# A change to a kernel

A Trainium2 kernel in Tile for eight cores. Each change is traced through the code before it is run; then its result is given, and at the end why.

## The kernel

This version passes the check below.

~~~python
import ml_dtypes
import numpy as np
import concourse.bass as bass
from concourse import mybir
BF = mybir.dt.bfloat16
F32 = mybir.dt.float32
I8 = mybir.dt.int8
F16 = mybir.dt.float16
F32R = mybir.dt.float32r
ALU = mybir.AluOpType
ACT = mybir.ActivationFunctionType
AX = mybir.AxisListType
ALLC = ("core_a", "core_b", "hbm")
GROUPS = [list(range(8))]
def input_shard_spec():
    return {
        "x": (ALLC, None, None, None),
        "L0_ffn_w_gate": (ALLC, None),
        "L0_ffn_w_up": (ALLC, None),
        "L0_ffn_w_down": (ALLC, None),
    }
def _consts():
    S = np.zeros((256, 128), np.float32)
    sc = np.zeros((256,), np.float32)
    low = np.zeros((256,), np.float32)
    for base, lvl, high in ((0, 1, 0), (64, 1, 1), (128, 2, 0), (160, 2, 1), (192, 3, 0), (224, 3, 1)):
        w = 1 << lvl
        for i in range(128 // w):
            S[base + i, i * w:(i + 1) * w] = 1.0
            if high:
                S[base + i, i * w + w // 2:(i + 1) * w] = -1.0
            sc[base + i] = 2.0 ** -lvl
            low[base + i] = 1 - high
    c1 = (S * sc[:, None]).T
    salh = np.zeros((128, 2, 256), np.float32)
    sb = np.zeros((128, 2, 128), np.float32)
    for l in range(2):
        s = S[l * 128:(l + 1) * 128]
        lo = low[l * 128:(l + 1) * 128][:, None]
        salh[:, l, :128] = s * lo
        salh[:, l, 128:] = s * (1 - lo)
        sb[:, l] = s
    mask = np.zeros((128, 208), np.float32)
    sel = np.zeros((128, 4, 9), np.float32)
    for p in range(128):
        q = p % 32
        mask[p, q * 3:q * 3 + 3] = 2
        if p < 64 or q < 16:
            mask[p, 96 + q * 3:96 + q * 3 + 3] = 4 if p < 64 else 8
        if 64 <= p < 80:
            mask[p, 192 + p - 64] = 8
        blk = p // 32
        if p >= 64:
            sel[p, 0, 1] = 1
        sel[p, 1, 0 if p < 64 else 2] = 1
        if blk in (1, 3):
            sel[p, 2, 4] = 1
        if blk == 2:
            sel[p, 2, 6] = 1
        sel[p, 3, 3 if blk in (0, 2) else 5] = 1
    bsel = np.zeros((128, 128), np.float32)
    bsel[0, :] = 1
    bsel[1, :64] = 1
    bsel[2, 64:] = 1
    c2 = np.concatenate([salh.reshape(128, 512), sb.reshape(128, 256), mask, np.eye(128, dtype=np.float32), sel.reshape(128, 36), bsel], axis=1)
    return c1.astype(ml_dtypes.bfloat16), c2.astype(np.float16)
def kernel(tc, ins, outs):
    nc = tc.nc
    out = outs[0]
    x = ins["x"]
    c1_np, c2_np = _consts()
    def I(n):
        h = ins[n]
        return h[tuple(slice(None) for _ in h.shape)]
    c1_d = nc.inline_tensor(c1_np, name="haar_fwd")
    c2_d = nc.inline_tensor(c2_np, name="haar_inv")
    id_d = nc.inline_tensor(np.eye(128, dtype=np.float32), name="ident_f32")
    V, A, P, T = nc.vector, nc.scalar, nc.gpsimd, nc.tensor
    with tc.sbuf_pool(name="sb", bufs=1) as sb, tc.psum_pool(name="ps", bufs=1) as ps, tc.manual_schedule():
        def st(shape, dt=F32, name=None):
            return sb.tile(shape, dt, name=name)
        def bank(k, dt=F32, shape=(128, 512), name=None):
            return ps.tile(list(shape), dt, tag=f"bank{k}", name=name or f"bank{k}")
        zz = st([128, 512], BF, "zz")
        V.memset(zz[:], 0.0)
        junk = bank(7, name="junk")
        def fill(n):
            for _ in range(n):
                T.matmul(junk[:], lhsT=zz[:, 0:128], rhs=zz[:], start=True, stop=True, skip_group_check=True)
        X = st([128, 2, 256], BF, "X")
        nc.sync.dma_start(out=X[:], in_=x[0, :, :, 0].rearrange("(r p) c -> p r c", p=128))
        ST = st([128, 256], BF, "ST")
        nc.sync.dma_start(out=ST[:], in_=c1_d[:, :])
        W1 = st([128, 2, 2, 2, 64, 3], BF, "W1")
        W23 = st([128, 768], BF, "W23")
        Wa = st([128, 2, 2, 16], BF, "Wa")
        nhalf = st([128, 1], F32, "nhalf")
        V.memset(nhalf[:], -0.5)
        V.memset(W1[0:64, :, 0], 0.0)
        P.memset(W23[:], 0.0)
        V.memset(Wa[:], 0.0)
        W2 = W23[0:64, :].rearrange("p (R h C n j) -> p R h C n j", R=2, h=2, C=2, j=3)
        W3 = W23[64:128, 0:384].rearrange("p (R h C n j) -> p R h C n j", R=2, h=2, C=2, j=3)
        d3 = I("L0_tok_Wd3").rearrange("(b R i C n) j -> b i R (C n j)", b=3, R=2, i=64, C=2)
        d2 = I("L0_tok_Wd2").rearrange("(b R i C n) j -> b i R (C n j)", b=3, R=2, i=32, C=2)
        d1 = I("L0_tok_Wd1").rearrange("(b R i C n) j -> b i R (C n j)", b=3, R=2, i=16, C=2)
        da = I("L0_tok_Wa").rearrange("(R i C n) o -> i R (C n o)", R=2, i=16, C=2)
        def wdst(w, r0, n, hf):
            return w[r0:r0 + n, :, hf].rearrange("p R C n j -> p R (C n j)")
        C2 = st([128, 512 + 256 + 208 + 128 + 36 + 128], F16, "C2")
        SaLH = C2[:, 0:512]
        Sb = C2[:, 512:768].rearrange("p (l n) -> p l n", l=2)
        maskC = C2[:, 768:976]
        identb = C2[:, 976:1104]
        selC = C2[:, 1104:1140].rearrange("p (k e) -> p k e", k=4)
        bsel = C2[:, 1140:1268]
        brow = st([128, 9], BF, "brow")
        V.memset(brow[:], 0.0)
        V.memset(brow[0:1, 8:9], -1e30)
        Wc = st([128, 256], F32R, "Wc")
        V.memset(Wc[64:128, :].bitcast(F32), 0.0)
        Wg = st([88, 2, 256], BF, "Wg")
        Wdn = st([32, 704], BF, "Wdn")
        clip = st([128, 2], BF, "clip")
        hv = st([64, 3], BF, "hv")
        identf = st([128, 128], F32, "identf")
        Wdb = st([128, 2, 128], F32R, "Wdb")
        Wd = st([128, 2, 256], F32R, "Wd")
        nc.sync.dma_start(out=wdst(W1, 64, 64, 0), in_=d3[0])
        nc.sync.dma_start(out=wdst(W1, 0, 64, 1), in_=d3[1])
        nc.sync.dma_start(out=wdst(W1, 64, 64, 1), in_=d3[2])
        nc.sync.dma_start(out=C2[:], in_=c2_d[:, :])
        nc.sync.dma_start(out=Wg[:, 0, :], in_=I("L0_ffn_w_gate"))
        nc.sync.dma_start(out=Wg[:, 1, :], in_=I("L0_ffn_w_up"))
        nc.sync.dma_start(out=Wdn[:], in_=I("L0_ffn_w_down"))
        nc.sync.dma_start(out=brow[0:1, 0:3], in_=I("L0_tok_bd3").unsqueeze(0))
        nc.sync.dma_start(out=brow[1:2, 3:6], in_=I("L0_tok_bd2").unsqueeze(0))
        nc.sync.dma_start(out=brow[2:3, 3:6], in_=I("L0_tok_bd1").unsqueeze(0))
        nc.sync.dma_start(out=brow[0:1, 6:7], in_=I("L0_tok_ba").unsqueeze(0))
        nc.sync.dma_start(out=clip[:, 0:1], in_=I("L0_ffn_clip_x").unsqueeze(0).to_broadcast([128, 1]))
        nc.sync.dma_start(out=clip[:, 1:2], in_=I("L0_ffn_clip_down").unsqueeze(0).to_broadcast([128, 1]))
        nc.sync.dma_start(out=hv[:, 2:3], in_=I("L0_attn_A").unsqueeze(1))
        nc.sync.dma_start(out=hv[:, 0:1], in_=I("L0_attn_bdelta").unsqueeze(1))
        nc.sync.dma_start(out=hv[:, 1:2], in_=I("L0_attn_bb").unsqueeze(1))
        nc.sync.dma_start(out=identf[:], in_=id_d[:, :])
        for (w, d, q) in ((W2, d2, 32), (W3, d1, 16)):
            P.dma_start(out=wdst(w, 32, q, 0), in_=d[0])
            P.dma_start(out=wdst(w, 0, q, 1), in_=d[1])
            P.dma_start(out=wdst(w, 32, q, 1), in_=d[2])
        P.dma_start(out=Wa[64:80].rearrange("p R C n -> p R (C n)"), in_=da)
        P.dma_start(out=Wdb[:, :, 0:64], in_=I("L0_attn_Wdelta").rearrange("(k p) h -> p k h", p=128))
        P.dma_start(out=Wdb[:, :, 64:128], in_=I("L0_attn_Wb").rearrange("(k p) h -> p k h", p=128))
        P.dma_start(out=Wd[:], in_=I("L0_attn_Wd").rearrange("(k p) d -> p k d", p=128))
        P.dma_start(out=Wc[0:64, :], in_=I("L0_attn_Wc"))
        P.dma_start(out=Wc[64:65, :], in_=I("L0_attn_bc").unsqueeze(0))
        P.dma_start(out=Wc[65:66, :], in_=I("L0_attn_bd").unsqueeze(0))
        ones = st([128, 128], F32, "ones")
        V.memset(ones[:], 1.0)
        half = st([128, 128], F32, "half")
        V.memset(half[:], 0.0)
        V.memset(half[0:64, 0:64], 1.0)
        V.memset(half[64:128, 64:128], 1.0)
        Z23 = st([128, 2, 2, 128], F16, "Z23")
        V.memset(Z23[:], 0.0)
        Z23r = st([128, 2, 2, 128], F32R, "Z23r")
        V.memset(Z23r[:].bitcast(F32), 0.0)
        warm = st([128, 1], F32, "warm")
        A.activation(warm[:], nhalf[:], ACT.Exp)
        STr = st([128, 256], F32R, "STr")
        V.tensor_copy(STr[:], ST[:])
        fill(5)
        Y = st([128, 2, 2, 256], F32R, "Y")
        for C in range(2):
            yp = bank(C, name="yp")
            for R in range(2):
                T.matmul(yp[:, R * 256:(R + 1) * 256], lhsT=X[:, R, C * 128:(C + 1) * 128], rhs=ST[:], start=True, stop=True)
            if C == 0:
                A.copy(Y[:, C].rearrange("p r n -> p (r n)"), yp[:])
            else:
                V.tensor_copy(Y[:, C].rearrange("p r n -> p (r n)"), yp[:])
        fill(2)
        Z1 = st([128, 2, 2, 128], F16, "Z1")
        Z1r = st([128, 2, 2, 128], F32R, "Z1r")
        zp1 = bank(2, name="zp1")
        zp2 = bank(3, name="zp2")
        for C in range(2):
            for R in range(2):
                b = R * 2 + C
                T.matmul(zp1[:, b * 128:(b + 1) * 128], lhsT=Y[:, C, R, 0:128], rhs=STr[:, 0:128], start=True, stop=True)
                T.matmul(zp2[:, b * 128:(b + 1) * 128], lhsT=Y[:, C, R, 128:256], rhs=STr[:, 128:256], start=True, stop=True)
        SaLHr = st([128, 512], F32R, "SaLHr")
        V.tensor_copy(SaLHr[:], SaLH)
        A.copy(Z1[:].rearrange("p r c n -> p (r c n)"), zp1[:])
        A.copy(Z1r[:].rearrange("p r c n -> p (r c n)"), zp1[:])
        zp2v = zp2[:].rearrange("p (r c n) -> p (r c) n", r=2, c=2)
        for z in (Z23, Z23r):
            zv = z[:].rearrange("p r c n -> p (r c) n")
            V.tensor_copy(zv[0:64, :, 0:64], zp2v[0:64, :, 0:64])
            V.tensor_copy(zv[64:128, :, 64:128], zp2v[64:128, :, 64:128])
        fill(2)
        tm = st([128, 208], F32, "tm")
        V.memset(tm[:, 192:208], 0.0)
        tp = bank(4, name="tp")
        for g in range(4):
            gs = slice(32 * g, 32 * g + 32)
            for b in range(4):
                R, C = b // 2, b % 2
                n0 = 32 * (g % 2)
                T.matmul(tp[gs, 0:96], lhsT=Z1[:, R, C, gs], rhs=W1[:, R, g // 2, C, n0:n0 + 32, :].rearrange("p n j -> p (n j)"),
                         start=(b == 0), stop=(b == 3), tile_position=(0, 32 * g), skip_group_check=True)
        U1 = st([128, 4, 256], F32R, "U1")
        U23 = st([128, 4, 256], F32R, "U23")
        def inverse_rows(l, Z, U):
            for h in range(2):
                up = bank((1, 5, 6, 0)[l * 2 + h], name="up")
                for q in range(2):
                    b = 2 * h + q
                    T.matmul(up[:, q * 256:(q + 1) * 256], lhsT=Z[:, b // 2, b % 2, :], rhs=SaLHr[:, l * 256:(l + 1) * 256], start=True, stop=True)
                A.copy(U[:, 2 * h:2 * h + 2].rearrange("p b n -> p (b n)"), up[:])
        inverse_rows(0, Z1r, U1)
        for g in range(4):
            gs = slice(32 * g, 32 * g + 32)
            w = 96 if g < 2 else 48
            for b in range(4):
                R, C = b // 2, b % 2
                o = ((R * 2 + g % 2) * 2 + C) * w
                T.matmul(tp[gs, 96:192], lhsT=Z23[:, R, C, gs], rhs=W23[:, o:o + 96],
                         start=(b == 0), stop=(b == 3), tile_position=(0, 32 * g), skip_group_check=True)
        for b in range(4):
            R, C = b // 2, b % 2
            T.matmul(tp[64:96, 192:208], lhsT=Z23[:, R, C, 64:96], rhs=Wa[:, R, C, :],
                     start=(b == 0), stop=(b == 3), tile_position=(0, 64), skip_group_check=True)
        inverse_rows(1, Z23r, U23)
        V.tensor_tensor(out=tm[:, 0:192], in0=tp[:, 0:192], in1=maskC[:, 0:192], op=ALU.mult)
        V.tensor_tensor(out=tm[64:96, 192:208], in0=tp[64:96, 192:208], in1=maskC[64:96, 192:208], op=ALU.mult)
        rs = st([128, 7], F32, "rs")
        V.tensor_reduce(out=rs[:, 0:6].rearrange("p (l j) -> p l j", l=2), in_=tm[:, 0:192].rearrange("p (l n j) -> p l j n", l=2, j=3), axis=AX.X, op=ALU.add)
        V.tensor_reduce(out=rs[:, 6:7], in_=tm[:, 192:208], axis=AX.X, op=ALU.add)
        wmx = st([88, 2], F32, "wmx")
        V.tensor_reduce(out=wmx[:], in_=Wg[:], axis=AX.X, op=ALU.max, apply_absolute_value=True)
        winv = st([88, 2], F32, "winv")
        V.reciprocal(winv[:], wmx[:])
        lg = bank(5, name="lg")
        T.matmul(lg[:, 0:9], lhsT=bsel, rhs=brow[:], start=True, stop=False, skip_group_check=True)
        T.matmul(lg[:, 0:3], lhsT=ones[:], rhs=rs[:, 0:3], start=False, stop=False, skip_group_check=True)
        T.matmul(lg[:, 3:7], lhsT=half[:], rhs=rs[:, 3:7], start=False, stop=True, skip_group_check=True)
        fill(6)
        cf = st([128, 2], F32, "cf")
        V.tensor_copy(cf[:], clip[:])
        hvf = st([64, 3], F32, "hvf")
        V.tensor_copy(hvf[:], hv[:])
        cge = st([128, 2], F32, "cge")
        P.tensor_scalar(out=cge[:], in0=cf[:], scalar1=0.0, scalar2=None, op0=ALU.is_ge)
        capt = st([64, 256], F32, "capt")
        P.memset(capt[:], 20.0)
        cpos = st([128, 2], F32, "cpos")
        A.activation(cpos[:], cf[:], ACT.Abs)
        ce = st([128, 2], F32, "ce")
        A.activation(ce[:], cpos[:], ACT.Exp, scale=-1.0)
        cd = st([128, 2], F32, "cd")
        P.tensor_scalar(out=cd[:], in0=ce[:], scalar1=1.0, scalar2=None, op0=ALU.add)
        cn = st([128, 2], F32, "cn")
        lgv = lg[:, 0:9].rearrange("p (g s) -> p g s", s=3)
        mx = st([128, 3], F32, "mx")
        V.tensor_reduce(out=mx[:], in_=lgv, axis=AX.X, op=ALU.max)
        dl = st([128, 3, 3], F32, "dl")
        V.tensor_tensor(out=dl[:], in0=lgv, in1=mx[:].unsqueeze(2).to_broadcast([128, 3, 3]), op=ALU.subtract)
        ex = st([128, 3, 3], F32, "ex")
        A.activation(ex[:], dl[:], ACT.Exp)
        apos = st([64, 1], F32, "apos")
        A.activation(apos[:], hvf[:, 2:3], ACT.Softplus)
        sm = st([128, 3], F32, "sm")
        V.tensor_reduce(out=sm[:], in_=ex[:], axis=AX.X, op=ALU.add)
        e4 = st([128, 4, 9], F32, "e4")
        V.tensor_tensor(out=e4[:], in0=ex[:].rearrange("p g s -> p (g s)").unsqueeze(1).to_broadcast([128, 4, 9]), in1=selC, op=ALU.mult)
        sr = st([128, 3], F32, "sr")
        V.reciprocal(sr[:], sm[:])
        w4 = st([128, 4, 9], F32, "w4")
        V.tensor_tensor(out=w4[:].rearrange("p k (g s) -> p k g s", s=3), in0=e4[:].rearrange("p k (g s) -> p k g s", s=3),
                        in1=sr[:].unsqueeze(1).unsqueeze(3).to_broadcast([128, 4, 3, 3]), op=ALU.mult)
        wt = st([128, 4], F32, "wt")
        V.tensor_reduce(out=wt[:], in_=w4[:], axis=AX.X, op=ALU.add)
        WS = []
        for k, l in ((0, 0), (1, 0), (3, 1), (2, 1)):
            w = st([128, 128], F32R, f"WS{k}")
            V.tensor_scalar(out=w[:], in0=Sb[:, l, :], scalar1=wt[:, k:k + 1], scalar2=None, op0=ALU.mult)
            WS.append(w)
        winv127 = st([88, 2], F32, "winv127")
        V.tensor_scalar(out=winv127[:], in0=winv[:], scalar1=127.0, scalar2=None, op0=ALU.mult)
        dmx = st([32, 1], F32, "dmx")
        V.tensor_reduce(out=dmx[:], in_=Wdn[:], axis=AX.X, op=ALU.max, apply_absolute_value=True)
        dinv = st([32, 1], F32, "dinv")
        V.reciprocal(dinv[:], dmx[:])
        V.tensor_scalar(out=dinv[:], in0=dinv[:], scalar1=127.0, scalar2=None, op0=ALU.mult)
        wq = st([88, 2, 256], I8, "wq")
        wdq = st([88, 2, 256], F16, "wdq")
        for g in range(2):
            P.tensor_scalar(out=wq[:, g], in0=Wg[:, g], scalar1=winv127[:, g:g + 1], scalar2=None, op0=ALU.mult)
        for g in range(2):
            P.tensor_scalar(out=wdq[:, g], in0=wq[:, g], scalar1=wmx[:, g:g + 1], scalar2=None, op0=ALU.mult)
        dq = st([32, 704], I8, "dq")
        ddq = st([32, 704], F16, "ddq")
        crec = st([128, 2], F32, "crec")
        V.reciprocal(crec[:], cd[:])
        V.tensor_tensor(out=cn[:], in0=ce[:], in1=cge[:], op=ALU.max)
        sig = st([128, 2], F32, "sig")
        V.scalar_tensor_tensor(out=sig[:], in0=cn[:], scalar=1.0 / 127.0, in1=crec[:], op0=ALU.mult, op1=ALU.mult)
        identS = st([128, 2, 128], F32, "identS")
        A.activation(dq[:], Wdn[:], ACT.Copy, scale=dinv[:])
        for j in range(2):
            A.activation(identS[:, j], identf[:], ACT.Copy, scale=sig[:, j:j + 1])
        V.tensor_scalar(out=ddq[:], in0=dq[:], scalar1=dmx[:], scalar2=None, op0=ALU.mult)
        H = [bank(2, shape=(128, 256), name="H0"), bank(3, shape=(128, 256), name="H1")]
        for R in range(2):
            for i, (U, o) in enumerate(((U1, 0), (U1, 128), (U23, 128), (U23, 0))):
                for C in range(2):
                    T.matmul(H[R][:, C * 128:(C + 1) * 128], lhsT=U[:, R * 2 + C, o:o + 128], rhs=WS[i][:], start=(i == 0 and C == 0), stop=False, skip_group_check=True)
        fill(4)
        wtp = bank(5, F16, (128, 1024), name="wtp")
        for g in range(2):
            for k in range(2):
                T.transpose(wtp[:, (g * 2 + k) * 88:(g * 2 + k + 1) * 88], wdq[:, g, k * 128:(k + 1) * 128], identb[0:88, 0:88])
        for k in range(6):
            n = 128 if k < 5 else 64
            T.transpose(wtp[0:n, 512 + k * 32:512 + (k + 1) * 32], ddq[:, k * 128:k * 128 + n], identb[0:32, 0:32])
        def layernorm(dst, tag):
            mv = st([128, 2, 2], F32, "mv" + tag)
            rstd = st([128, 2], F32, "rstd" + tag)
            ve = st([128, 2], F32, "ve" + tag)
            bs = st([128, 2, 6], F32, "bs" + tag)
            for R in range(2):
                V.bn_stats(bs[:, R], H[R][:])
            for R in range(2):
                V.bn_aggr(mv[:, R, :], bs[:, R])
            for R in range(2):
                V.tensor_scalar(out=ve[:, R:R + 1], in0=mv[:, R, 1:2], scalar1=1e-5, scalar2=None, op0=ALU.add)
                P.tensor_tensor(out=rstd[:, R:R + 1], in0=ve[:, R:R + 1], in1=nhalf[:], op=ALU.pow)
            for R in range(2):
                V.tensor_scalar(out=dst[:, R, :], in0=H[R][:], scalar1=mv[:, R, 0:1], scalar2=rstd[:, R:R + 1], op0=ALU.subtract, op1=ALU.mult)
        GU = st([128, 4, 768], F16, "GU")
        WDN = st([128, 6, 256], F16, "WDN")
        wgT = st([128, 4, 88], F16, "wgT")
        wdT = st([128, 6, 32], F16, "wdT")
        P.memset(wdT[64:128, 5, :], 0.0)
        P.memset(GU[:, :, 704:768], 0.0)
        cs = st([64, 257], F32, "cs")
        P.memset(cs[:, 0:1], 0.0)
        hT = st([128, 256], F32R, "hT")
        P.memset(hT[64:128, :].bitcast(F32), 1.0)
        xn = st([128, 2, 256], F32, "xn")
        layernorm(xn, "a")
        xnT = st([128, 2, 256], F32R, "xnT")
        for R in range(2):
            xp = bank((4, 6)[R], name="xp")
            for k in range(2):
                T.transpose(xp[:, k * 128:(k + 1) * 128], xn[:, R, k * 128:(k + 1) * 128], identf[:])
            A.copy(xnT[:, :, R * 128:(R + 1) * 128], xp[:, 0:256].rearrange("p (k t) -> p k t", k=2))
        V.tensor_copy(wgT[:].rearrange("p a i -> p (a i)"), wtp[:, 0:352])
        V.tensor_copy(wdT[:, 0:5, :].rearrange("p k d -> p (k d)"), wtp[:, 512:672])
        V.tensor_copy(wdT[0:64, 5, :], wtp[0:64, 672:704])
        with tc.collective(replica_groups=GROUPS, shared_outs=[GU[:], WDN[:]], sems=2) as cc:
            i1 = cc.remote_dma_broadcast_einops(GU[:, :, 0:704], wgT[:], remote_sem=cc.sems[0], repeat="R p a i -> S p a (R i)")
            i2 = cc.remote_dma_broadcast_einops(WDN[:], wdT[:], remote_sem=cc.sems[1], repeat="R p k d -> S p k (R d)")
            cc.wait_inc(cc.sems[0], i1, acquire=[GU[:]])
            cc.wait_inc(cc.sems[1], i2, acquire=[WDN[:]])
        fill(2)
        anegs = st([64, 1], F32, "anegs")
        V.tensor_scalar(out=anegs[:], in0=apos[:], scalar1=-1.0, scalar2=None, op0=ALU.mult)
        cap = st([64, 1], F32, "cap")
        V.reciprocal(cap[:], apos[:])
        V.tensor_scalar(out=capt[:], in0=capt[:], scalar1=cap[:], scalar2=None, op0=ALU.mult)
        zd, zB = bank(0, shape=(64, 256), name="zd"), bank(1, shape=(64, 256), name="zB")
        for h, z in enumerate((zd, zB)):
            for k in range(2):
                T.matmul(z[:], lhsT=Wdb[:, k, h * 64:(h + 1) * 64], rhs=xnT[:, k, :], start=(k == 0), stop=(k == 1))
        for R in range(2):
            for k in range(2):
                T.matmul(H[R][:], lhsT=xnT[:, k, R * 128:(R + 1) * 128], rhs=Wd[:, k, :], start=False, stop=False, skip_group_check=True)
        fill(6)
        dt_ = st([64, 256], F32, "delta")
        A.activation(dt_[:], zd[:], ACT.Softplus, bias=hvf[:, 0:1])
        A.activation(warm[0:64, :], dt_[:, 0:1], ACT.Exp)
        V.tensor_tensor_scan(out=cs[:, 1:257], data0=dt_[:], data1=capt[:], initial=0.0, op0=ALU.add, op1=ALU.min)
        df = st([64, 256], F32, "df")
        V.tensor_tensor(out=df[:], in0=cs[:, 1:257], in1=cs[:, 0:256], op=ALU.subtract)
        rr = st([64, 256], F32, "rr")
        A.activation(rr[:], df[:], ACT.Exp, scale=anegs[:])
        bbar = st([64, 256], F32, "bbar")
        V.scalar_tensor_tensor(out=bbar[:], in0=zB[:], scalar=hvf[:, 1:2], in1=dt_[:], op0=ALU.add, op1=ALU.mult)
        V.tensor_tensor_scan(out=hT[0:64, :], data0=bbar[:], data1=rr[:], initial=0.0, op0=ALU.add, op1=ALU.mult)
        for R in range(2):
            T.matmul(H[R][:], lhsT=hT[:, R * 128:(R + 1) * 128], rhs=Wc[:], start=False, stop=True, skip_group_check=True)
        def global_scale(pm, j, tag, bk, nfill, nfill2):
            fill(nfill)
            tpm = bank(bk, name="tpm" + tag)
            T.matmul(tpm[:, 0:128], lhsT=pm[:].to_broadcast([128, 128]), rhs=identS[:, j], start=True, stop=True)
            fill(nfill2)
            g1 = st([128, 1], F32, "g1" + tag)
            V.tensor_reduce(out=g1[:], in_=tpm[:, 0:128], axis=AX.X, op=ALU.max)
            ev = st([128, 8], F32, "ev" + tag)
            with tc.collective(replica_groups=GROUPS, shared_outs=[ev[:]], sems=1) as cc:
                inc = cc.remote_dma_broadcast_einops(ev[:], g1[:], remote_sem=cc.sems[0], repeat="R p c -> S p (R c)")
                cc.wait_inc(cc.sems[0], inc, acquire=[ev[:]])
            s = st([128, 1], F32, "s" + tag)
            V.tensor_reduce(out=s[:], in_=ev[:], axis=AX.X, op=ALU.max)
            inv = st([128, 1], F32, "inv" + tag)
            V.reciprocal(inv[:], s[:])
            s127 = st([128, 1], F32, "s127" + tag)
            V.tensor_scalar(out=s127[:], in0=s[:], scalar1=1.0 / 127.0, scalar2=None, op0=ALU.mult)
            return s127, inv
        fill(7)
        xm = st([128, 2, 256], F32, "xm")
        layernorm(xm, "b")
        h2 = st([128, 2, 256], F32, "h2")
        for R in range(2):
            A.copy(h2[:, R], H[R][:])
        A.activation(warm[:], h2[:, 0, 0:1], ACT.Silu)
        pm2 = st([128, 2], F32, "pm2")
        xt = bank(5, name="xt")
        for R in range(2):
            V.tensor_reduce(out=pm2[:, R:R + 1], in_=xm[:, R], axis=AX.X, op=ALU.max, apply_absolute_value=True)
            for k in range(2):
                T.transpose(xt[:, k * 256 + R * 128:k * 256 + (R + 1) * 128], xm[:, R, k * 128:(k + 1) * 128], identf[:])
        pmx = st([128, 1], F32, "pmx")
        V.tensor_reduce(out=pmx[:], in_=pm2[:], axis=AX.X, op=ALU.max)
        sx, ix = global_scale(pmx, 0, "x", 4, 1, 10)
        xq8 = st([128, 2, 256], I8, "xq8")
        xq = st([128, 2, 256], F16, "xq")
        V.tensor_scalar(out=xq8[:, 0], in0=xt[:, 0:256], scalar1=ix[:], scalar2=None, op0=ALU.mult)
        A.activation(xq8[:, 1], xt[:, 256:512], ACT.Copy, scale=ix[:])
        V.tensor_copy(xq[:, 0], xq8[:, 0])
        A.copy(xq[:, 1], xq8[:, 1])
        hh = st([128, 6, 256], F32, "hh")
        hm = st([128, 4], F32, "hm")
        chunks = ((0, 2, 0, 1), (2, 2, 6, 4), (4, 1, 2, 2), (5, 1, 3, 3))
        for c, (k0, nk, bg, bu) in enumerate(chunks):
            if bg == bu:
                bb = bank(bg, name=f"gu{c}")
                gp, upp = bb[:, 0:256], bb[:, 256:512]
            else:
                gp, upp = bank(bg, name=f"g{c}")[:], bank(bu, name=f"u{c}")[:]
            for k in range(2):
                for dst, a in ((gp, 0), (upp, 1)):
                    for t in range(nk):
                        kt = k0 + t
                        T.matmul(dst[:, t * 256:(t + 1) * 256], lhsT=GU[:, a * 2 + k, kt * 128:(kt + 1) * 128], rhs=xq[:, k, :], start=(k == 0 and t == 0 and (a == 0 or bg != bu)), stop=(k == 1), skip_group_check=True)
            sg = st([128, nk * 256], F32, f"sg{c}")
            A.activation(sg[:], gp, ACT.Silu, scale=sx[:])
            V.scalar_tensor_tensor(out=hh[:, k0:k0 + nk, :].rearrange("p t n -> p (t n)"), in0=upp, scalar=sx[:], in1=sg[:], op0=ALU.mult, op1=ALU.mult)
            if c:
                j0, jn = chunks[c - 1][:2]
                V.tensor_reduce(out=hm[:, c - 1:c], in_=hh[:, j0:j0 + jn, :].rearrange("p t n -> p (t n)"), axis=AX.X, op=ALU.max, apply_absolute_value=True)
        V.tensor_reduce(out=hm[:, 3:4], in_=hh[:, 5, :], axis=AX.X, op=ALU.max, apply_absolute_value=True)
        pmh = st([128, 1], F32, "pmh")
        V.tensor_reduce(out=pmh[:], in_=hm[:], axis=AX.X, op=ALU.max)
        sh, ih = global_scale(pmh, 1, "h", 5, 6, 10)
        hq8 = st([128, 6, 256], I8, "hq8")
        hqb = st([128, 6, 256], F16, "hqb")
        fo = [bank(R, shape=(128, 256), name=f"fo{R}") for R in range(2)]
        V.tensor_scalar(out=hq8[:, 0:2], in0=hh[:, 0:2], scalar1=ih[:], scalar2=None, op0=ALU.mult)
        A.activation(hq8[:, 2:4], hh[:, 2:4], ACT.Copy, scale=ih[:])
        V.tensor_scalar(out=hq8[:, 4:6], in0=hh[:, 4:6], scalar1=ih[:], scalar2=None, op0=ALU.mult)
        V.tensor_copy(hqb[:, 0:2], hq8[:, 0:2])
        A.copy(hqb[:, 2:4], hq8[:, 2:4])
        V.tensor_copy(hqb[:, 4:6], hq8[:, 4:6])
        ob = st([128, 2, 256], BF, "ob")
        for kt in (0, 1, 4, 5, 2, 3):
            for R in range(2):
                T.matmul(fo[R][:], lhsT=hqb[:, kt, R * 128:(R + 1) * 128], rhs=WDN[:, kt, :], start=(kt == 0), stop=(kt == 3))
        for R in range(2):
            V.scalar_tensor_tensor(out=ob[:, R], in0=fo[R][:], scalar=sh[:], in1=h2[:, R], op0=ALU.mult, op1=ALU.add)
        E = [st([128, 8, 256], BF, f"E{R}") for R in range(2)]
        with tc.collective(replica_groups=GROUPS, shared_outs=[E[0][:], E[1][:]], sems=2) as cc:
            inc = [cc.remote_dma_broadcast_einops(E[R][:], ob[:, R], remote_sem=cc.sems[R], repeat="R p c -> S p R c") for R in range(2)]
            for R in range(2):
                cc.wait_inc(cc.sems[R], inc[R], acquire=[E[R][:]])
        for R in range(2):
            for b in range(0, 8, 4):
                nc.sync.dma_start(out=out[b:b + 4, R * 128:(R + 1) * 128].rearrange("b p c -> p b c"), in_=E[R][:, b:b + 4, :])
~~~

## The check

Each version is built for the chip and then run in the instruction-level simulator with its race detector on. The run must end, and the outputs must be finite and agree with the reference within bounds. A version can fail by a data race, a semaphore race, a deadlock, NaN or inf, wrong values, a read of memory that it has not written, or a refusal by the build. The simulator fills memory that was never written with NaN and refuses most reads of bytes that still belong to an earlier tile. Tile gives a tile its slot at its first write; tiles of one tag take their slots in the order in which the code first writes them, while other ready work may be reordered; a deadlock over slots is found when the kernel is built.

## Change 1, to the kernel above

~~~diff
--- before.py
+++ after.py
@@ -2,6 +2,7 @@
 import numpy as np
 import concourse.bass as bass
 from concourse import mybir
+from concourse.replica_groups import get_cc_xor_peer_info
 BF = mybir.dt.bfloat16
 F32 = mybir.dt.float32
 I8 = mybir.dt.int8
@@ -130,6 +131,7 @@
         nc.sync.dma_start(out=wdst(W1, 0, 64, 1), in_=d3[1])
         nc.sync.dma_start(out=wdst(W1, 64, 64, 1), in_=d3[2])
         nc.sync.dma_start(out=C2[:], in_=c2_d[:, :])
+        nc.sync.dma_start(out=Wa[64:80].rearrange("p R C n -> p R (C n)"), in_=da)
         nc.sync.dma_start(out=Wg[:, 0, :], in_=I("L0_ffn_w_gate"))
         nc.sync.dma_start(out=Wg[:, 1, :], in_=I("L0_ffn_w_up"))
         nc.sync.dma_start(out=Wdn[:], in_=I("L0_ffn_w_down"))
@@ -147,7 +149,6 @@
             P.dma_start(out=wdst(w, 32, q, 0), in_=d[0])
             P.dma_start(out=wdst(w, 0, q, 1), in_=d[1])
             P.dma_start(out=wdst(w, 32, q, 1), in_=d[2])
-        P.dma_start(out=Wa[64:80].rearrange("p R C n -> p R (C n)"), in_=da)
         P.dma_start(out=Wdb[:, :, 0:64], in_=I("L0_attn_Wdelta").rearrange("(k p) h -> p k h", p=128))
         P.dma_start(out=Wdb[:, :, 64:128], in_=I("L0_attn_Wb").rearrange("(k p) h -> p k h", p=128))
         P.dma_start(out=Wd[:], in_=I("L0_attn_Wd").rearrange("(k p) d -> p k d", p=128))
@@ -168,7 +169,7 @@
         A.activation(warm[:], nhalf[:], ACT.Exp)
         STr = st([128, 256], F32R, "STr")
         V.tensor_copy(STr[:], ST[:])
-        fill(5)
+        fill(4)
         Y = st([128, 2, 2, 256], F32R, "Y")
         for C in range(2):
             yp = bank(C, name="yp")
@@ -178,7 +179,6 @@
                 A.copy(Y[:, C].rearrange("p r n -> p (r n)"), yp[:])
             else:
                 V.tensor_copy(Y[:, C].rearrange("p r n -> p (r n)"), yp[:])
-        fill(2)
         Z1 = st([128, 2, 2, 128], F16, "Z1")
         Z1r = st([128, 2, 2, 128], F32R, "Z1r")
         zp1 = bank(2, name="zp1")
@@ -217,7 +217,6 @@
                     b = 2 * h + q
                     T.matmul(up[:, q * 256:(q + 1) * 256], lhsT=Z[:, b // 2, b % 2, :], rhs=SaLHr[:, l * 256:(l + 1) * 256], start=True, stop=True)
                 A.copy(U[:, 2 * h:2 * h + 2].rearrange("p b n -> p (b n)"), up[:])
-        inverse_rows(0, Z1r, U1)
         for g in range(4):
             gs = slice(32 * g, 32 * g + 32)
             w = 96 if g < 2 else 48
@@ -230,6 +229,7 @@
             R, C = b // 2, b % 2
             T.matmul(tp[64:96, 192:208], lhsT=Z23[:, R, C, 64:96], rhs=Wa[:, R, C, :],
                      start=(b == 0), stop=(b == 3), tile_position=(0, 64), skip_group_check=True)
+        inverse_rows(0, Z1r, U1)
         inverse_rows(1, Z23r, U23)
         V.tensor_tensor(out=tm[:, 0:192], in0=tp[:, 0:192], in1=maskC[:, 0:192], op=ALU.mult)
         V.tensor_tensor(out=tm[64:96, 192:208], in0=tp[64:96, 192:208], in1=maskC[64:96, 192:208], op=ALU.mult)
@@ -238,17 +238,15 @@
         V.tensor_reduce(out=rs[:, 6:7], in_=tm[:, 192:208], axis=AX.X, op=ALU.add)
         wmx = st([88, 2], F32, "wmx")
         V.tensor_reduce(out=wmx[:], in_=Wg[:], axis=AX.X, op=ALU.max, apply_absolute_value=True)
-        winv = st([88, 2], F32, "winv")
-        V.reciprocal(winv[:], wmx[:])
         lg = bank(5, name="lg")
         T.matmul(lg[:, 0:9], lhsT=bsel, rhs=brow[:], start=True, stop=False, skip_group_check=True)
         T.matmul(lg[:, 0:3], lhsT=ones[:], rhs=rs[:, 0:3], start=False, stop=False, skip_group_check=True)
         T.matmul(lg[:, 3:7], lhsT=half[:], rhs=rs[:, 3:7], start=False, stop=True, skip_group_check=True)
         fill(6)
         cf = st([128, 2], F32, "cf")
-        V.tensor_copy(cf[:], clip[:])
+        P.tensor_copy(cf[:], clip[:])
         hvf = st([64, 3], F32, "hvf")
-        V.tensor_copy(hvf[:], hv[:])
+        P.tensor_copy(hvf[:], hv[:])
         cge = st([128, 2], F32, "cge")
         P.tensor_scalar(out=cge[:], in0=cf[:], scalar1=0.0, scalar2=None, op0=ALU.is_ge)
         capt = st([64, 256], F32, "capt")
@@ -263,8 +261,28 @@
         lgv = lg[:, 0:9].rearrange("p (g s) -> p g s", s=3)
         mx = st([128, 3], F32, "mx")
         V.tensor_reduce(out=mx[:], in_=lgv, axis=AX.X, op=ALU.max)
+        winv = st([88, 2], F32, "winv")
+        V.reciprocal(winv[:], wmx[:])
         dl = st([128, 3, 3], F32, "dl")
         V.tensor_tensor(out=dl[:], in0=lgv, in1=mx[:].unsqueeze(2).to_broadcast([128, 3, 3]), op=ALU.subtract)
+        winv127 = st([88, 2], F32, "winv127")
+        V.tensor_scalar(out=winv127[:], in0=winv[:], scalar1=127.0, scalar2=None, op0=ALU.mult)
+        GU = st([128, 4, 768], F16, "GU")
+        WDN = st([128, 6, 256], F16, "WDN")
+        wgT = st([128, 4, 88], F16, "wgT")
+        wdT = st([128, 6, 32], F16, "wdT")
+        P.memset(wdT[64:128, 5, :], 0.0)
+        P.memset(GU[:, :, 704:768], 0.0)
+        cs = st([64, 257], F32, "cs")
+        P.memset(cs[:, 0:1], 0.0)
+        hT = st([128, 256], F32R, "hT")
+        P.memset(hT[64:128, :].bitcast(F32), 1.0)
+        wq = st([88, 2, 256], I8, "wq")
+        wdq = st([88, 2, 256], F16, "wdq")
+        for g in range(2):
+            P.tensor_scalar(out=wq[:, g], in0=Wg[:, g], scalar1=winv127[:, g:g + 1], scalar2=None, op0=ALU.mult)
+        for g in range(2):
+            P.tensor_scalar(out=wdq[:, g], in0=wq[:, g], scalar1=wmx[:, g:g + 1], scalar2=None, op0=ALU.mult)
         ex = st([128, 3, 3], F32, "ex")
         A.activation(ex[:], dl[:], ACT.Exp)
         apos = st([64, 1], F32, "apos")
@@ -285,85 +303,69 @@
             w = st([128, 128], F32R, f"WS{k}")
             V.tensor_scalar(out=w[:], in0=Sb[:, l, :], scalar1=wt[:, k:k + 1], scalar2=None, op0=ALU.mult)
             WS.append(w)
-        winv127 = st([88, 2], F32, "winv127")
-        V.tensor_scalar(out=winv127[:], in0=winv[:], scalar1=127.0, scalar2=None, op0=ALU.mult)
         dmx = st([32, 1], F32, "dmx")
         V.tensor_reduce(out=dmx[:], in_=Wdn[:], axis=AX.X, op=ALU.max, apply_absolute_value=True)
-        dinv = st([32, 1], F32, "dinv")
-        V.reciprocal(dinv[:], dmx[:])
-        V.tensor_scalar(out=dinv[:], in0=dinv[:], scalar1=127.0, scalar2=None, op0=ALU.mult)
-        wq = st([88, 2, 256], I8, "wq")
-        wdq = st([88, 2, 256], F16, "wdq")
-        for g in range(2):
-            P.tensor_scalar(out=wq[:, g], in0=Wg[:, g], scalar1=winv127[:, g:g + 1], scalar2=None, op0=ALU.mult)
-        for g in range(2):
-            P.tensor_scalar(out=wdq[:, g], in0=wq[:, g], scalar1=wmx[:, g:g + 1], scalar2=None, op0=ALU.mult)
-        dq = st([32, 704], I8, "dq")
-        ddq = st([32, 704], F16, "ddq")
-        crec = st([128, 2], F32, "crec")
-        V.reciprocal(crec[:], cd[:])
-        V.tensor_tensor(out=cn[:], in0=ce[:], in1=cge[:], op=ALU.max)
-        sig = st([128, 2], F32, "sig")
-        V.scalar_tensor_tensor(out=sig[:], in0=cn[:], scalar=1.0 / 127.0, in1=crec[:], op0=ALU.mult, op1=ALU.mult)
-        identS = st([128, 2, 128], F32, "identS")
-        A.activation(dq[:], Wdn[:], ACT.Copy, scale=dinv[:])
-        for j in range(2):
-            A.activation(identS[:, j], identf[:], ACT.Copy, scale=sig[:, j:j + 1])
-        V.tensor_scalar(out=ddq[:], in0=dq[:], scalar1=dmx[:], scalar2=None, op0=ALU.mult)
         H = [bank(2, shape=(128, 256), name="H0"), bank(3, shape=(128, 256), name="H1")]
         for R in range(2):
             for i, (U, o) in enumerate(((U1, 0), (U1, 128), (U23, 128), (U23, 0))):
                 for C in range(2):
                     T.matmul(H[R][:, C * 128:(C + 1) * 128], lhsT=U[:, R * 2 + C, o:o + 128], rhs=WS[i][:], start=(i == 0 and C == 0), stop=False, skip_group_check=True)
         fill(4)
+        def layernorm(dst, tag, between=lambda step: None):
+            mv = st([128, 2, 2], F32, "mv" + tag)
+            rstd = st([128, 2], F32, "rstd" + tag)
+            ve = st([128, 2], F32, "ve" + tag)
+            bs = st([128, 2, 6], F32, "bs" + tag)
+            def norm(R):
+                V.tensor_scalar(out=dst[:, R, :], in0=H[R][:], scalar1=mv[:, R, 0:1], scalar2=rstd[:, R:R + 1], op0=ALU.subtract, op1=ALU.mult)
+            V.bn_stats(bs[:, 0], H[0][:])
+            between(0)
+            V.bn_aggr(mv[:, 0, :], bs[:, 0])
+            between(1)
+            V.tensor_scalar(out=ve[:, 0:1], in0=mv[:, 0, 1:2], scalar1=1e-5, scalar2=None, op0=ALU.add)
+            P.tensor_tensor(out=rstd[:, 0:1], in0=ve[:, 0:1], in1=nhalf[:], op=ALU.pow)
+            V.bn_stats(bs[:, 1], H[1][:])
+            between(2)
+            V.bn_aggr(mv[:, 1, :], bs[:, 1])
+            between(3)
+            V.tensor_scalar(out=ve[:, 1:2], in0=mv[:, 1, 1:2], scalar1=1e-5, scalar2=None, op0=ALU.add)
+            P.tensor_tensor(out=rstd[:, 1:2], in0=ve[:, 1:2], in1=nhalf[:], op=ALU.pow)
+            norm(0)
+            between(4)
+            norm(1)
+        xn = st([128, 2, 256], F32, "xn")
+        dinv = st([32, 1], F32, "dinv")
+        dinv127 = st([32, 1], F32, "dinv127")
+        crec = st([128, 2], F32, "crec")
+        sig = st([128, 2], F32, "sig")
+        def between(step):
+            if step == 0:
+                V.reciprocal(dinv[:], dmx[:])
+            if step == 1:
+                V.tensor_scalar(out=dinv127[:], in0=dinv[:], scalar1=127.0, scalar2=None, op0=ALU.mult)
+            if step == 2:
+                V.reciprocal(crec[:], cd[:])
+                V.tensor_tensor(out=cn[:], in0=ce[:], in1=cge[:], op=ALU.max)
+            if step == 3:
+                V.scalar_tensor_tensor(out=sig[:], in0=cn[:], scalar=1.0 / 127.0, in1=crec[:], op0=ALU.mult, op1=ALU.mult)
+        layernorm(xn, "a", between)
+        dq = st([32, 704], I8, "dq")
+        ddq = st([32, 704], F16, "ddq")
+        A.activation(dq[:], Wdn[:], ACT.Copy, scale=dinv127[:])
+        V.tensor_scalar(out=ddq[:], in0=dq[:], scalar1=dmx[:], scalar2=None, op0=ALU.mult)
+        identS = st([128, 2, 128], F32, "identS")
+        xnT = st([128, 2, 256], F32R, "xnT")
+        for j in range(2):
+            P.tensor_scalar(out=identS[:, j], in0=identf[:], scalar1=sig[:, j:j + 1], scalar2=None, op0=ALU.mult)
+        for R in range(2):
+            xp = bank((4, 6)[R], name="xp")
+            for k in range(2):
+                T.transpose(xp[:, k * 128:(k + 1) * 128], xn[:, R, k * 128:(k + 1) * 128], identf[:])
+            A.copy(xnT[:, :, R * 128:(R + 1) * 128], xp[:, 0:256].rearrange("p (k t) -> p k t", k=2))
         wtp = bank(5, F16, (128, 1024), name="wtp")
         for g in range(2):
             for k in range(2):
                 T.transpose(wtp[:, (g * 2 + k) * 88:(g * 2 + k + 1) * 88], wdq[:, g, k * 128:(k + 1) * 128], identb[0:88, 0:88])
-        for k in range(6):
-            n = 128 if k < 5 else 64
-            T.transpose(wtp[0:n, 512 + k * 32:512 + (k + 1) * 32], ddq[:, k * 128:k * 128 + n], identb[0:32, 0:32])
-        def layernorm(dst, tag):
-            mv = st([128, 2, 2], F32, "mv" + tag)
-            rstd = st([128, 2], F32, "rstd" + tag)
-            ve = st([128, 2], F32, "ve" + tag)
-            bs = st([128, 2, 6], F32, "bs" + tag)
-            for R in range(2):
-                V.bn_stats(bs[:, R], H[R][:])
-            for R in range(2):
-                V.bn_aggr(mv[:, R, :], bs[:, R])
-            for R in range(2):
-                V.tensor_scalar(out=ve[:, R:R + 1], in0=mv[:, R, 1:2], scalar1=1e-5, scalar2=None, op0=ALU.add)
-                P.tensor_tensor(out=rstd[:, R:R + 1], in0=ve[:, R:R + 1], in1=nhalf[:], op=ALU.pow)
-            for R in range(2):
-                V.tensor_scalar(out=dst[:, R, :], in0=H[R][:], scalar1=mv[:, R, 0:1], scalar2=rstd[:, R:R + 1], op0=ALU.subtract, op1=ALU.mult)
-        GU = st([128, 4, 768], F16, "GU")
-        WDN = st([128, 6, 256], F16, "WDN")
-        wgT = st([128, 4, 88], F16, "wgT")
-        wdT = st([128, 6, 32], F16, "wdT")
-        P.memset(wdT[64:128, 5, :], 0.0)
-        P.memset(GU[:, :, 704:768], 0.0)
-        cs = st([64, 257], F32, "cs")
-        P.memset(cs[:, 0:1], 0.0)
-        hT = st([128, 256], F32R, "hT")
-        P.memset(hT[64:128, :].bitcast(F32), 1.0)
-        xn = st([128, 2, 256], F32, "xn")
-        layernorm(xn, "a")
-        xnT = st([128, 2, 256], F32R, "xnT")
-        for R in range(2):
-            xp = bank((4, 6)[R], name="xp")
-            for k in range(2):
-                T.transpose(xp[:, k * 128:(k + 1) * 128], xn[:, R, k * 128:(k + 1) * 128], identf[:])
-            A.copy(xnT[:, :, R * 128:(R + 1) * 128], xp[:, 0:256].rearrange("p (k t) -> p k t", k=2))
-        V.tensor_copy(wgT[:].rearrange("p a i -> p (a i)"), wtp[:, 0:352])
-        V.tensor_copy(wdT[:, 0:5, :].rearrange("p k d -> p (k d)"), wtp[:, 512:672])
-        V.tensor_copy(wdT[0:64, 5, :], wtp[0:64, 672:704])
-        with tc.collective(replica_groups=GROUPS, shared_outs=[GU[:], WDN[:]], sems=2) as cc:
-            i1 = cc.remote_dma_broadcast_einops(GU[:, :, 0:704], wgT[:], remote_sem=cc.sems[0], repeat="R p a i -> S p a (R i)")
-            i2 = cc.remote_dma_broadcast_einops(WDN[:], wdT[:], remote_sem=cc.sems[1], repeat="R p k d -> S p k (R d)")
-            cc.wait_inc(cc.sems[0], i1, acquire=[GU[:]])
-            cc.wait_inc(cc.sems[1], i2, acquire=[WDN[:]])
-        fill(2)
         anegs = st([64, 1], F32, "anegs")
         V.tensor_scalar(out=anegs[:], in0=apos[:], scalar1=-1.0, scalar2=None, op0=ALU.mult)
         cap = st([64, 1], F32, "cap")
@@ -373,6 +375,9 @@
         for h, z in enumerate((zd, zB)):
             for k in range(2):
                 T.matmul(z[:], lhsT=Wdb[:, k, h * 64:(h + 1) * 64], rhs=xnT[:, k, :], start=(k == 0), stop=(k == 1))
+        for k in range(6):
+            n = 128 if k < 5 else 64
+            T.transpose(wtp[0:n, 512 + k * 32:512 + (k + 1) * 32], ddq[:, k * 128:k * 128 + n], identb[0:32, 0:32])
         for R in range(2):
             for k in range(2):
                 T.matmul(H[R][:], lhsT=xnT[:, k, R * 128:(R + 1) * 128], rhs=Wd[:, k, :], start=False, stop=False, skip_group_check=True)
@@ -380,6 +385,14 @@
         dt_ = st([64, 256], F32, "delta")
         A.activation(dt_[:], zd[:], ACT.Softplus, bias=hvf[:, 0:1])
         A.activation(warm[0:64, :], dt_[:, 0:1], ACT.Exp)
+        V.tensor_copy(wgT[:].rearrange("p a i -> p (a i)"), wtp[:, 0:352])
+        V.tensor_copy(wdT[:, 0:5, :].rearrange("p k d -> p (k d)"), wtp[:, 512:672])
+        V.tensor_copy(wdT[0:64, 5, :], wtp[0:64, 672:704])
+        with tc.collective(replica_groups=GROUPS, shared_outs=[GU[:], WDN[:]], sems=2) as cc:
+            i1 = cc.remote_dma_broadcast_einops(GU[:, :, 0:704], wgT[:], remote_sem=cc.sems[0], repeat="R p a i -> S p a (R i)")
+            i2 = cc.remote_dma_broadcast_einops(WDN[:], wdT[:], remote_sem=cc.sems[1], repeat="R p k d -> S p k (R d)")
+            cc.wait_inc(cc.sems[0], i1, acquire=[GU[:]])
+            cc.wait_inc(cc.sems[1], i2, acquire=[WDN[:]])
         V.tensor_tensor_scan(out=cs[:, 1:257], data0=dt_[:], data1=capt[:], initial=0.0, op0=ALU.add, op1=ALU.min)
         df = st([64, 256], F32, "df")
         V.tensor_tensor(out=df[:], in0=cs[:, 1:257], in1=cs[:, 0:256], op=ALU.subtract)
@@ -410,26 +423,26 @@
             return s127, inv
         fill(7)
         xm = st([128, 2, 256], F32, "xm")
+        pm2 = st([128, 2], F32, "pm2")
         layernorm(xm, "b")
         h2 = st([128, 2, 256], F32, "h2")
         for R in range(2):
             A.copy(h2[:, R], H[R][:])
         A.activation(warm[:], h2[:, 0, 0:1], ACT.Silu)
-        pm2 = st([128, 2], F32, "pm2")
-        xt = bank(5, name="xt")
+        xt = [bank(5, name="xt0"), bank(6, name="xt1")]
         for R in range(2):
             V.tensor_reduce(out=pm2[:, R:R + 1], in_=xm[:, R], axis=AX.X, op=ALU.max, apply_absolute_value=True)
             for k in range(2):
-                T.transpose(xt[:, k * 256 + R * 128:k * 256 + (R + 1) * 128], xm[:, R, k * 128:(k + 1) * 128], identf[:])
+                T.transpose(xt[k][:, R * 128:(R + 1) * 128], xm[:, R, k * 128:(k + 1) * 128], identf[:])
         pmx = st([128, 1], F32, "pmx")
         V.tensor_reduce(out=pmx[:], in_=pm2[:], axis=AX.X, op=ALU.max)
-        sx, ix = global_scale(pmx, 0, "x", 4, 1, 10)
-        xq8 = st([128, 2, 256], I8, "xq8")
+        sx, ix = global_scale(pmx, 0, "x", 4, 1, 8)
+        xq8 = [st([128, 256], I8, f"xq8{k}") for k in range(2)]
         xq = st([128, 2, 256], F16, "xq")
-        V.tensor_scalar(out=xq8[:, 0], in0=xt[:, 0:256], scalar1=ix[:], scalar2=None, op0=ALU.mult)
-        A.activation(xq8[:, 1], xt[:, 256:512], ACT.Copy, scale=ix[:])
-        V.tensor_copy(xq[:, 0], xq8[:, 0])
-        A.copy(xq[:, 1], xq8[:, 1])
+        V.tensor_scalar(out=xq8[0][:], in0=xt[0][:, 0:256], scalar1=ix[:], scalar2=None, op0=ALU.mult)
+        A.activation(xq8[1][:], xt[1][:, 0:256], ACT.Copy, scale=ix[:])
+        V.tensor_copy(xq[:, 0], xq8[0][:])
+        A.copy(xq[:, 1], xq8[1][:])
         hh = st([128, 6, 256], F32, "hh")
         hm = st([128, 4], F32, "hm")
         chunks = ((0, 2, 0, 1), (2, 2, 6, 4), (4, 1, 2, 2), (5, 1, 3, 3))
@@ -439,9 +452,9 @@
                 gp, upp = bb[:, 0:256], bb[:, 256:512]
             else:
                 gp, upp = bank(bg, name=f"g{c}")[:], bank(bu, name=f"u{c}")[:]
-            for k in range(2):
-                for dst, a in ((gp, 0), (upp, 1)):
-                    for t in range(nk):
+            for dst, a in ((gp, 0), (upp, 1)):
+                for t in range(nk):
+                    for k in range(2):
                         kt = k0 + t
                         T.matmul(dst[:, t * 256:(t + 1) * 256], lhsT=GU[:, a * 2 + k, kt * 128:(kt + 1) * 128], rhs=xq[:, k, :], start=(k == 0 and t == 0 and (a == 0 or bg != bu)), stop=(k == 1), skip_group_check=True)
             sg = st([128, nk * 256], F32, f"sg{c}")
@@ -453,27 +466,42 @@
         V.tensor_reduce(out=hm[:, 3:4], in_=hh[:, 5, :], axis=AX.X, op=ALU.max, apply_absolute_value=True)
         pmh = st([128, 1], F32, "pmh")
         V.tensor_reduce(out=pmh[:], in_=hm[:], axis=AX.X, op=ALU.max)
-        sh, ih = global_scale(pmh, 1, "h", 5, 6, 10)
+        sh, ih = global_scale(pmh, 1, "h", 5, 6, 8)
         hq8 = st([128, 6, 256], I8, "hq8")
         hqb = st([128, 6, 256], F16, "hqb")
         fo = [bank(R, shape=(128, 256), name=f"fo{R}") for R in range(2)]
-        V.tensor_scalar(out=hq8[:, 0:2], in0=hh[:, 0:2], scalar1=ih[:], scalar2=None, op0=ALU.mult)
-        A.activation(hq8[:, 2:4], hh[:, 2:4], ACT.Copy, scale=ih[:])
-        V.tensor_scalar(out=hq8[:, 4:6], in0=hh[:, 4:6], scalar1=ih[:], scalar2=None, op0=ALU.mult)
-        V.tensor_copy(hqb[:, 0:2], hq8[:, 0:2])
-        A.copy(hqb[:, 2:4], hq8[:, 2:4])
-        V.tensor_copy(hqb[:, 4:6], hq8[:, 4:6])
+        for a in (0, 2):
+            for kt in (a, a + 1):
+                V.tensor_scalar(out=hq8[:, kt], in0=hh[:, kt], scalar1=ih[:], scalar2=None, op0=ALU.mult)
+            for kt in (a, a + 1):
+                V.tensor_copy(hqb[:, kt], hq8[:, kt])
+        A.activation(hq8[:, 4:6], hh[:, 4:6], ACT.Copy, scale=ih[:])
+        A.copy(hqb[:, 4:6], hq8[:, 4:6])
         ob = st([128, 2, 256], BF, "ob")
-        for kt in (0, 1, 4, 5, 2, 3):
+        def down(kt, R, first=False, last=False):
+            T.matmul(fo[R][:], lhsT=hqb[:, kt, R * 128:(R + 1) * 128], rhs=WDN[:, kt, :], start=first, stop=last)
+        for kt in (0, 1, 4, 5):
             for R in range(2):
-                T.matmul(fo[R][:], lhsT=hqb[:, kt, R * 128:(R + 1) * 128], rhs=WDN[:, kt, :], start=(kt == 0), stop=(kt == 3))
+                down(kt, R, first=kt == 0)
+        for R in range(2):
+            down(2, R)
+            down(3, R, last=True)
         for R in range(2):
             V.scalar_tensor_tensor(out=ob[:, R], in0=fo[R][:], scalar=sh[:], in1=h2[:, R], op0=ALU.mult, op1=ALU.add)
         E = [st([128, 8, 256], BF, f"E{R}") for R in range(2)]
         with tc.collective(replica_groups=GROUPS, shared_outs=[E[0][:], E[1][:]], sems=2) as cc:
-            inc = [cc.remote_dma_broadcast_einops(E[R][:], ob[:, R], remote_sem=cc.sems[R], repeat="R p c -> S p R c") for R in range(2)]
-            for R in range(2):
-                cc.wait_inc(cc.sems[R], inc[R], acquire=[E[R][:]])
-        for R in range(2):
-            for b in range(0, 8, 4):
-                nc.sync.dma_start(out=out[b:b + 4, R * 128:(R + 1) * 128].rearrange("b p c -> p b c"), in_=E[R][:, b:b + 4, :])
+            for arm in tc.SwitchCoreId([mybir.EngineType.Pool], n=128):
+                rank = arm.logical % 8
+                if rank == 0:
+                    cc.wait_entry_barrier(synchronizes=[E[0][:], E[1][:]])
+                for R in range(2):
+                    if rank:
+                        peer = get_cc_xor_peer_info(arm.logical, rank)
+                        cc.remote_dma(E[R][:, rank, :], ob[:, R], remote_sem=cc.sems[R], pid=peer.peer_pid, routing_id=peer.peer_routing_id, dma_engine_mask=peer.peer_dma_mask)
+                    else:
+                        total = sum(bin(get_cc_xor_peer_info(arm.logical ^ r, r).peer_dma_mask).count("1") for r in range(1, 8))
+                        cc.wait_inc(cc.sems[R], total, acquire=[E[R][:, 1:8, :]])
+        for R in range(2):
+            nc.sync.dma_start(out=out[0, R * 128:(R + 1) * 128], in_=ob[:, R])
+        for R in range(2):
+            nc.sync.dma_start(out=out[1:8, R * 128:(R + 1) * 128].rearrange("b p c -> p b c"), in_=E[R][:, 1:8, :])
~~~

### Trace

1. The hunks in order:
- New import `get_cc_xor_peer_info`.
- The `Wa` load moves from Pool to the sync queue.
- `fill(5)` becomes `fill(4)`, and one `fill(2)` goes (bank 7).
- `inverse_rows(0, ...)` (banks 1, 5) moves behind the `tp` matmuls (bank 4).
- `winv` moves, and `cf`, `hvf` are copied on Pool.
- `winv127`, `GU`, `WDN`, `wgT`, `wdT`, `cs`, `hT`, `wq`, `wdq` move up.
- `layernorm` gains `between`; `dinv127` is new; `identS` is made on Pool.
- The `wtp` transposes (bank 5) are split around `zd`/`zB`, and the weight broadcast moves behind `dt_`.
- `xt` becomes banks 5 and 6, and `xq8` two tiles.
- The chunk matmuls change loop order; the quantising of `hq8` and the order of the down matmuls change.
- The last collective becomes a gather to rank 0, and `out` is written in two parts.

2. `Wa`. `V.memset(Wa[:], 0.0)` precedes the sync load in program order on the same tile, so the tile dependency orders them. The first read is `rhs=Wa[:, R, C, :]`. HWDGE cannot cast. The `L0_tok_ba` load already goes by sync into BF `brow`; the dtype of `L0_tok_Wa` itself is not printed, but the same weight family `L0_tok_Wd3` also goes by sync into BF `W1`. Nothing printed suggests a cast.

3. Is PSUM bank order still without a cycle? Bank 1: `yp`, `up`, `zB`, `u0`, `fo1`. Bank 5: `up`, `lg`, `wtp`, `xt0`, `tpmh`. Bank 6: `up`, `xp1`, `xt1`, `g1`. Bank 4: `tp`, `xp0`, `tpmx`, `u1`. For bank 5, `lg` is last read by `V.tensor_tensor(out=dl[:]...)`, long before `wtp`. The last read of `wtp` is `V.tensor_copy(wdT[0:64, 5, :], ...)`, and `xt[0]` starts after `layernorm(xm, "b")`. For bank 6, `xt[1]` is read by `A.activation(xq8[1][:], ...)` before the chunk-1 gate matmul. No tag has a later tile written before an earlier one's last read.

4. Engine queues, looking for a circular wait. Pool: `cf`, `hvf`, `cge`, `capt`, `cd` (waits on ScalarE `ce`), memsets, `wq`/`wdq` (wait on Vector `winv127`), the two `pow`, `identS`. ScalarE: `cpos`, `ce`, `ex`, `apos`, `dq`, then `xnT`. `winv127` on Vector needs only `wmx` and the preceding `dl`, which needs PE `lg`. PE reaches `lg` without Pool compute output beyond the early memsets and loads. `norm(0)` waits for `rstd`, and Pool's `pow` for wq/wdq before it; those wait on nothing later. `sig` is written in step 3, before `norm(0)`, and needs `cd`, `ce`, `cge`, all earlier. The graph runs forward.

5. Are the new names written before use? `dinv` is written at step 0, `dinv127` at step 1, then `scale=dinv127[:]`. `crec` and `cn` come at step 2, `sig` at step 3. The second layernorm uses the default `between`, which does nothing. `identS` on Pool has SBUF operands only, which suits an engine that cannot touch PSUM. It reads nothing that another Pool core wrote: `identf` comes by a sync DMA and `sig` from Vector.

6. `wtp` filled in two parts. Gate/up take columns 0–351, down takes 512–703 in F16: 1408 bytes of 2048. The Trainium skill's page on PSUM says a 2-byte transpose clears the bank's written bits and never accumulates; each block has an even count (88 or 32) and an even start, so pairs stay in aligned words. The `zd`/`zB` matmuls between them use banks 0 and 1. `ddq` is made on Vector before PE needs it, and its `dq` waits on `dinv127`.

7. The tp groups. The 96:192 groups start in bank 4 after the 0:96 groups end, so clearing bits costs nothing; moving `up` behind them changes only bank 1/5 timing. `yp` C=1 has been copied to `Y` before `up` takes bank 1.

8. Chunk order, c=0: `gp` t=0 k=0 starts and clears the bank; t=0 k=1 adds; t=1 k=0 has start False on cleared bits, so it overwrites; t=1 k=1 adds. In c=2 (one bank, nk=1) `gp` k=0 starts, k=1 adds, `upp` k=0 overwrites on clear bits, k=1 adds. c=3 is the same in bank 3. The sums are right.

9. Quantising. Vector writes `hqb` 0, 1, 2, 3 and ScalarE 4:6, so all six are written. The down groups start at kt=0, pass 1, 4, 5, 2 and stop at 3 for each R, in banks 0 and 1. `WDN` and `GU` are acquired earlier.

10. The weight broadcast. `wgT` and `wdT` are complete before it, including the Pool memset of `wdT[64:128, 5, :]`. `GU[:, :, 704:768]` is memset outside the received columns 0:704. Vector's scan behind it does not read them.

11. The gather. The arm for rank 3 sends `ob[:, R]` into `E[R][:, 3, :]` of peer 3 xor 3 = 0; rank 7 likewise fills slot 7. Rank 0 receives slots 1..7. Its total sums the mask bits of `get_cc_xor_peer_info(arm.logical ^ r, r)`, which for logical 0 is sender r with xor r, exactly the sender's `peer_dma_mask`. Each R has its own semaphore, so no increment of one can satisfy the other, and the wait is for the full count. In arm 8 the values are 8 xor r, the same pattern.

12. Is a remote write ordered behind rank 0's readiness? Senders call no explicit `wait_entry_barrier`; only the rank-0 arm, which has no `remote_dma`, calls it. Whether `remote_dma` performs that wait itself is in code left out. `E` has its own tile name and no earlier reader on rank 0, so no previous data can be harmed.

13. Ranks 1–7 run `out[1:8] <- E[R][:, 1:8, :]` with nothing ever received there. Those bytes stay unwritten, and `out[0]` holds the rank's own image. If each core's output were compared, this would give NaN. The printed check does not say which core's output counts; rank 0's is complete: slot 0 from `ob`, slots 1..7 from `E` after the waits. `E` takes its own tile, so a refused read of another tile's bytes is not indicated.

14. Weighing. Compute, banks and queues close by printed lines. The riskiest access is the read of `E` on ranks 1–7, along with the unseen entry protocol. On rank 0, `cc.wait_inc(cc.sems[R], total, acquire=[E[R][:, 1:8, :]])` closes it. The forecast is a pass, with NaN in the other ranks' outputs as the main rival.

Verdict before the run: it passes the check (chance of passing: 70 in 100).

### Result

The version read memory that it had not written, or went out of bounds.

~~~text
concourse.bass_interp.WorkerFailure: Worker process crashed during simulation: 3 (exit code 1), 4 (exit code 1), 5 (exit code 1), 6 (exit code 1), 7 (exit code 1), 8 (exit code 1)
Worker 3 raised RuntimeError: Attempt to read data for sbuf tensor E0_639 (id: 120) accessed memory that's uninitialized
(The other workers' errors are in this exception's `raised`, and on stderr.)
~~~

## Trying a fix

Step 13 found this: worker 3's E0_639 is tile `E0`, read uninitialized by the `out[1:8, ...]` store on a rank that receives nothing. A repair must supply local bytes in slots 1 to 7 before the collective, keeping the store common and the gather intact.

~~~diff
--- before.py
+++ after.py
@@ -490,4 +490,6 @@
             V.scalar_tensor_tensor(out=ob[:, R], in0=fo[R][:], scalar=sh[:], in1=h2[:, R], op0=ALU.mult, op1=ALU.add)
         E = [st([128, 8, 256], BF, f"E{R}") for R in range(2)]
+        for R in range(2):
+            P.memset(E[R][:, 1:8, :], 0.0)
         with tc.collective(replica_groups=GROUPS, shared_outs=[E[0][:], E[1][:]], sems=2) as cc:
             for arm in tc.SwitchCoreId([mybir.EngineType.Pool], n=128):
~~~

Every core now writes the slots that both final stores read, so ranks 1 to 7 store zeros instead of unwritten bytes. On rank 0 the memset must precede remote arrivals; `shared_outs` and the entry barrier likely order it. The main risks are a sender that does not wait for that barrier, and a comparison that includes the other ranks' outputs. No tile is added, so the space total stays. Chance of passing: 77 in 100.

The patched version passed the check.

The pass confirms that the unwritten slots were the refused bytes, and rank 0 passed with the memset before the gather; the patched version was not run on a chip. The memset quiets the check: ranks 1 to 7 store zeros that nobody sent, at the price of two Pool memsets on every core. "A repair must supply local bytes" is too strong: running the `out[1:8]` stores only on rank 0 would remove the read. The forecast guessed at the left-out barrier order.

## Why change 1 failed

The rule comes from the check: a store's read of SBUF bytes that the core has not written, and that no peer has sent it, is refused, whether or not the result is used. Before the change the broadcast filled all eight slots of `E` on every core, and `wait_inc` made the stores wait for them. Now only the arm with `rank == 0` receives, and a declared count puts no bytes into the others' `E`.

On a chip the read of unwritten SBUF by itself stops nothing: ranks 1 to 7 would store stale bytes in the same rows of `out`, while rank 0's result comes from received data.

The trace in hindsight. Step 13 found the exact access, "Those bytes stay unwritten", and then dismissed it. It assumed that the fault could show only if each core's `out` were compared, as NaN, and looked only at the "read of another tile's bytes" rule. The printed check also lists "a read of memory that it has not written" as a failure, and that applies to the store's source on any core. The store stands after the arms with no test of `rank`, so the read was certain on every schedule. The pass of the patched version, where ranks 1 to 7 store zeros, suggests that those copies are not compared.

Step 14 then said that on rank 0 `cc.wait_inc(cc.sems[R], total, acquire=[E[R][:, 1:8, :]])` "closes it". That is true of rank 0, but it supplies no write on ranks 1 to 7, where the step itself had placed the risk. The named rival, NaN in the outputs, was also the wrong failure, since the read is refused before any output is judged.

Step 1 also miscounted, without bearing on the result: the diff removes two `fill(2)` calls, one after `Y` and one after the old weight broadcast, and it shortens the second fill of both `global_scale` calls from 10 to 8.

To carry over. When an all-core broadcast becomes a gather to one rank, check for each non-receiving core who writes every byte that the common code after the arms reads. A dead output does not excuse an unwritten source in this checker.
